# A change to a kernel

A Trainium2 kernel in raw Bass. Each change is traced through the code before it is run; then its result is given, and at the end why.

## The inputs

From the reference program:

~~~python
kernel_name = 'mk_adaln_ffn_d1_seqx_r4_1af548'
~~~

The reference program's inputs, by name, type and shape:

~~~text
x: float32 [64, 64, 256]
cond_1024: float32 [64, 256]
L0_cond_gate_w: float32 [768, 4]
L0_cond_gate_b: float32 [4]
L0_cond_time_w: float32 [256, 8]
L0_cond_time_b: float32 [8]
L0_cond_ew1: float32 [4, 256, 1024]
L0_cond_eb1: float32 [4, 1024]
L0_cond_ew2: float32 [4, 1024, 256]
L0_cond_eb2: float32 [4, 256]
L0_cond_sw1: float32 [256, 1024]
L0_cond_sb1: float32 [1024]
L0_cond_sw2: float32 [1024, 256]
L0_cond_sb2: float32 [256]
L0_ffn_index_b: int32 [512]
L0_ffn_index_t: int32 [512]
L0_ffn_sw1: float32 [128, 256]
L0_ffn_sb1: float32 [128]
L0_ffn_sw2: float32 [128, 256]
L0_ffn_sb2: float32 [128]
L0_ffn_sw3: float32 [256, 128]
L0_ffn_sb3: float32 [256]
L0_ffn_s_ln_g: float32 [128]
L0_ffn_s_ln_b: float32 [128]
L0_ffn_sg_w: float32 [1, 256]
L0_ffn_sg_b: float32 [1]
L0_ffn_eg_w: float32 [8, 256]
L0_ffn_eg_b: float32 [8]
L0_ffn_exp_bias: float32 [8]
L0_ffn_ew1: float32 [8, 128, 256]
L0_ffn_eb1: float32 [8, 128]
L0_ffn_ew2: float32 [8, 128, 256]
L0_ffn_eb2: float32 [8, 128]
L0_ffn_ew3: float32 [8, 256, 128]
L0_ffn_eb3: float32 [8, 256]
L0_ffn_sel_ln_g: float32 [128]
L0_ffn_sel_ln_b: float32 [128]
~~~

## The kernel

This version passes the check below. Parts that the changes do not touch are left out, as marked.

~~~python
from contextlib import ExitStack, contextmanager
import concourse.bass as bass
from concourse import mybir
F32 = mybir.dt.float32
F16 = mybir.dt.float16
I32 = mybir.dt.int32
ACT = mybir.ActivationFunctionType
ALU = mybir.AluOpType
AX = mybir.AxisListType
P = 128
NB, NT, D = 64, 64, 256
TOK = NB * NT
H = 1024
E, SH = 4, 4
DB, HB = D // P, H // P
# ... lines 16 to 19 left out
NS = TOK // CH
# ... lines 21 to 31 left out
NSLOT = -(-(NR * SLOTS + sum(LEAD)) // 4) * 4
# ... lines 33 to 36 left out
XC = TOK + SEG + 2
WE = 8192
FE, FH, M = 8, 128, 512
MG = M // P
EPS = 1e-5
ROUND = 12582912.0
NJ = FE + 1
# ... lines 44 to 46 left out
MGX = MG + 1
MX = MGX * P
FC = 512
NQ = TOK // FC
# ... lines 51 to 55 left out
def program(nc, a):
    with ExitStack() as ctx:
        def sb(name, shape, dt=F32):
            return ctx.enter_context(nc.sbuf_tensor(name, shape, dt))
        def sem(name):
            return ctx.enter_context(nc.semaphore(name))
# ... lines 62 to 68 left out
        ident = sb("ident", [P, P])
        onesm = sb("onesm", [P, P])
# ... lines 71 to 74 left out
        w3e = sb("w3e", [P, FE, D])
# ... lines 76 to 78 left out
        vals = sb("vals", [P, MG, 4], F16)
# ... lines 80 to 91 left out
        f4 = sb("f4", [P, 16, MG])
        kint = sb("kint", [P, 2, MG], I32)
        gams = sb("gams", [P, 2])
        W32 = W[:, :].bitcast(F32)
        ws32 = W32[:, WE // 2:WE]
        x32 = W32[:, WE:WE + DB * TOK].rearrange("p (d t) -> p d t", d=DB)
        xtok = X[:, :, 1:1 + TOK].rearrange("p k (b t) -> p k b t", t=NT)
        acols = acc[:, :, 0:NB * BS].rearrange("p k (b s) -> p k b s", s=BS)
        atok = acols[:, :, :, 1:1 + NT]
        lent = acc[:, 0, 10 * CB * BS:10 * CB * BS + 16 * NB]
        gsum = lent[:, 0:6 * NB].rearrange("p (d r b) -> p d r b", d=DB, r=3)
        gin = lent[:, 6 * NB:12 * NB].rearrange("p (k b) -> p k b", b=NB)
        cond = lent[:, 12 * NB:14 * NB].rearrange("p (d b) -> p d b", d=DB)
# ... lines 105 to 111 stand in the diff
        gcol = prep[:, 1936:1936 + MGX].bitcast(I32)
        slate = acc[:, :, NS1 * CB * BS:NB * BS]
        trow = acc[0:1, 0, 14 * CB * BS:14 * CB * BS + NSLOT]
        G = lease[0:NB, 0:28 * E].rearrange("p (n e) -> p n e", e=E)
        lead_at = lease[0:NB, 200:200 + E]
        gcnt = lease[0:NB, 28 * E:28 * E + E * NCNT].rearrange("p (e n) -> p e n", n=NCNT)
        gw = lease[:, 208:208 + 3 * DB * E].rearrange("p (k e) -> p k e", e=E)
        tw = lease[:, 232:232 + 2 * DB * E].rearrange("p (k e) -> p k e", e=2 * E)
        c0b = lease[:, :]
# ... lines 121 to 127 stand in the diff
        siota = xsw[:, 2 * NSLOT:4 * NSLOT].bitcast(F32)
        betm = xsw[:, 4 * NSLOT:4 * NSLOT + 2 * FE * FE].bitcast(F32).rearrange("p (e f) -> p e f", f=FE)
        yw = ytmp[:, :, :, :].rearrange("p a b c -> p (a b c)")
        lhs = yw[:, 0:260].bitcast(F16).rearrange("p (u k c) -> p u k c", u=2, k=2)
        lval = yw[:, 260:390]
        pair = yw[:, 390:390 + 2 * 12].rearrange("p (n u) -> p n u", u=2)
        srow = yw[0:1, 512:512 + NSLOT]
        fa = yw[0:1, 0:NSLOT]
        ps1 = [ctx.enter_context(nc.psum_tensor(f"ps_hidden{j}", [P, 512], F32)) for j in range(4)]
        psy2 = ctx.enter_context(nc.psum_tensor("ps_out", [P, 2, 512], F32))
        psy = [psy2[:, j, :] for j in range(2)]
        psg = ctx.enter_context(nc.psum_tensor("ps_small", [P, 512], F32))
        pst = ctx.enter_context(nc.psum_tensor("ps_turn", [P, 512], F32))
# ... lines 141 to 159 left out
        x_high = sem("x_high")
        r_split = sem("r_split")
        const_ready = sem("const_ready")
        x_staged = sem("x_staged")
        l1_done = sem("l1_done")
        h32_ready = sem("h32_ready")
        h_hi = sem("h_hi")
        h_ready = sem("h_ready")
        y_done = sem("y_done")
        y_taken = sem("y_taken")
        y_free = sem("y_free")
        summed_all = sem("summed_all")
# ... lines 172 to 178 stand in the diff
        pack_mm, rows_ready = sem("pack_mm"), sem("rows_ready")
        w3_in, vg_ready, v_hi, v_taken = sem("w3_in"), sem("vg_ready"), sem("v_hi"), sem("v_taken")
        ce_mm, ce_made, ce8_out, gcol_out = sem("ce_mm"), sem("ce_made"), sem("ce8_out"), sem("gcol_out")
        c0_mm, c0_ready = sem("c0_mm"), sem("c0_ready")
        xc_in = [sem(f"xc_in{q}") for q in range(2)]
        xc_out = [sem(f"xc_out{q}") for q in range(2)]
        xc_made = sem("xc_made")
        dv = sem("dv")
        cond_exp = sem("cond_exp")
        gate_in = sem("gate_in")
        gate_mm = sem("gate_mm")
        gate_log = sem("gate_log")
# ... lines 191 to 210 left out
        def half_w2(c):
            at = SH * WE + 4096 + c * 1024
            src = ws32[:, 2048 + c * 1024:3072 + c * 1024]
            return (a["sw2"][c * 512:(c + 1) * 512, :].rearrange("(k p) d -> p k d", p=P),
                    src.rearrange("p (k d) -> p k d", d=D), src, W[:, at:at + 1024], W[:, at + 2048:at + 3072], WS)
# ... lines 216 to 261 left out
        CR, GR = 3, 6
# ... lines 263 to 277 left out
        ce8 = yw[0:FE, 3 * D:4 * D]
        stf = stage[:, :, :].rearrange("p a b -> p (a b)")
        ctab = stf[0:1, 0:MX].bitcast(I32)
# ... lines 281 to 294 left out
        rstd = stf[:, 836:836 + NQ * MG]
        tms = stf[:, 868:868 + 2 * MG]
        qms = stf[:, 876:876 + 2 * MG]
        sums2 = stf[:, 884:884 + NQ * MG]
        roots2 = stf[:, 916:916 + NQ * MG]
        epss = stf[:, 948:949]
        ohT = stf[0:FE, 1024:1024 + P]
# ... lines 302 to 329 left out
        def centre_bank(n):
            return (ps1[3][:, :], ps1[2][:, :], psy[0][:, 0:P])[n]
        def last_bank(j):
            bank = (ps1[3][:, :], ps1[2][:, :], psy[0], pst[:, :], psg[:, :])[j // 2]
            return bank[:, j % 2 * D:(j % 2 + 1) * D]
        def row_bank(k, n):
            pair = (ps1[0], ps1[1]) if k in (5, 7) else (pst, psg)
# ... lines 337 to 353 left out
        def stage2_loads(sp):
            def rows_in(j):
                s = (NPIECE + j) % 2
                if j < 2:
                    sp.wait_ge(r_split, NPIECE - 1 + j)
                else:
                    sp.wait_ge(xc_out[s], 16 * (j // 2))
                sp.dma_start(stage[:, s, :].rearrange("p (n d) -> p n d", d=D),
                             a["xR"][j * FC:(j + 1) * FC, :].rearrange("(n p) d -> p n d", p=P)) \
                    .then_inc(xc_in[s], 16)
            def rows_out(j):
                s = (NPIECE + j) % 2
                sp.wait_ge(xc_made, j + 1)
                sp.dma_start(a["xc"][j], stage[:, s, :]).then_inc(xc_out[s], 16)
            rows_in(0)
            for j in range(1, NQ):
                rows_in(j)
                rows_out(j - 1)
# ... lines 372 to 377 stand in the diff
            sp.wait_ge(gcol_out, 16)
            sp.dma_start(ctab, a["gcols"].unsqueeze(0)).then_inc(misc_in, 16)
            for dst, src in ((rwr, a["rw"]), (rb, a["rb"].partition_broadcast(P)),
                             (eb, a["eb"].partition_broadcast(P))):
                sp.dma_start(dst, src).then_inc(misc_in, 16)
            sp.wait_ge(ce8_out, 16)
            sp.wait_ge(summed_all, 1)
            for k in range(NQ):
                if k == NQ - 1:
                    sp.wait_ge(late_done, 2)
                sp.dma_start(xw[:, :, k * D:(k + 1) * D],
                             a["xc"][k].rearrange("p (n d) -> p n d", d=D)).then_inc(x_rows_in[k], 16)
                if k == 1:
                    sp.dma_start(fwr, a["fw"]).then_inc(fwr_in, 16)
                    sp.dma_start(w3s, a["w3t"][:, 0:D]).then_inc(w3s_in, 16)
                    sp.dma_start(ce8, a["ce8"]).then_inc(ce8_in, 16)
            out = a["out"].rearrange("(k n p) d -> p k n d", p=P, n=MG)
            for k in range(NQ):
                for h in range(2):
                    sp.wait_ge(row_done, 2 * k + h + 1)
                    sp.dma_start(out[:, k, 2 * h:2 * h + 2, :],
                                 xw[:, 2 * h:2 * h + 2, k * D:(k + 1) * D]).then_inc(out_done, 16)
            sp.wait_ge(out_done, 16 * NH)
        def stage2_act(act):
            def c_high(k):
# ... lines 403 to 406 left out
                nc.scalar.activation(halves(k, 0), summed(k), ACT.Copy).then_inc(c_hi, 1)
# ... lines 408 to 413 left out
            def square(k):
                act.wait_ge(c_done, k + 1)
                for n in range(MG):
                    i = nc.scalar.activation(sq[:, k % 2, n * P:(n + 1) * P], psy[k % 2][:, n * P:(n + 1) * P],
                                             ACT.Square, accum_out=sums2[:, k * MG + n:k * MG + n + 1])
                i.then_inc(sq_ready, 1)
            def g_high(k):
# ... lines 421 to 423 left out
                nc.scalar.activation(ghl[:, k % GR, 0, :], g32[:, k % 2, :], ACT.Copy,
# ... lines 425 to 437 left out
            def gcentre(g, n):
                act.wait_ge(gcen_done, g * 3 + (n + 1))
                j0, j1 = PARTS[n][0], PARTS[n][0] + PARTS[n][1]
                for lo, hi, gain in ((0, 1, 0), (1, 4, 1)) if n == 0 else ((j0, j1, 1),):
                    nc.scalar.activation(gcg32[:, lo * P:hi * P], centre_bank(n)[:, (lo - j0) * P:(hi - j0) * P],
                                         ACT.Copy, scale=gam[:, gain:gain + 1])
                cols = slice(PARTS[n][0] * P, (PARTS[n][0] + PARTS[n][1]) * P)
                nc.scalar.activation(sqg[:, cols], centre_bank(n), ACT.Square).then_inc(gsq_ready, 1)
            def root(q):
                act.wait_ge(sq_ready, 2 * q + 6)
                two = slice((2 * q + 4) * MG, (2 * q + 6) * MG)
# ... lines 449 to 489 left out
        def stage2_pe(pe, output_late):
            pe.wait_ge(const2_ready, 1)
            def first(k):
                pe.wait_ge(c_hi, k + 1)
                for which in range(2):
# ... lines 495 to 497 left out
                    for xp, wp in ((0, 0), (0, 1), (1, 0)):
                        if which == 0 and xp == 1:
                            pe.wait_ge(c_lo, k + 1)
                        for db in range(DB):
                            mm = pe.matmul(ps1[which][:, :], fw(wp, which, db), chl[:, k % CR, 2 * xp + db, :],
                                           start=(n == 0), stop=(n == 5))
                            n += 1
                    mm.then_inc(ab_done[which], 1)
            def centre(k):
# ... lines 507 to 511 left out
                for n in range(MG):
                    for part in range(2):
                        mm = pe.matmul(psy[k % 2][:, n * P:(n + 1) * P], ghl[:, k % GR, part, n * P:(n + 1) * P], Cm,
                                       start=(part == 0), stop=(part == 1))
                mm.then_inc(c_done, 1)
            def second(k):
# ... lines 518 to 523 left out
                for n in range(MG):
                    for i, (gp, vp) in enumerate(((0, 0), (0, 1), (1, 0))):
                        mm = pe.matmul(row_bank(k, n), ghl[:, k % GR, gp, n * P:(n + 1) * P], V0[:, vp, :],
                                       start=(i == 0), stop=(i == 2))
                mm.then_inc(u_done, 1)
# ... lines 529 to 533 left out
            def gfirst(g, s):
                if s >= 2:
                    pe.wait_ge(gg_made, g * 5 + (s - 1))
                for j in range(SETS[s][0], SETS[s][0] + SETS[s][1]):
                    for which in range(2):
                        for db in range(DB):
                            mm = pe.matmul(product(which, j), fwg(j, which, db), cgT[:, db, :],
                                           start=(db == 0), stop=(db == DB - 1))
                mm.then_inc(gab_done, 1)
            def turn_hot(g):
                pe.wait_ge(hot2_ready, g + 1)
                pe.wait_ge(gg_made, g * 5 + 4)
                pe.transpose(ps1[3][0:FE, 0:P], roh, ident[:, :]).then_inc(hot_turned, 1)
# ... lines 547 to 555 left out
            def gvariance(g):
                pe.wait_ge(gsq_ready, g * 3 + 3)
                for j in range(NJ):
                    mm = pe.matmul(psy[0][:, D + j:D + j + 1], sqg[:, j * P:(j + 1) * P], onesm[:, 0:1],
                                   start=True, stop=True)
                mm.then_inc(gvar_mm, 1)
            def pick(g):
                pe.wait_ge(sq_ready, NQ)
                pe.matmul(psy[1][:, D:2 * D], ohT, ce8, start=True, stop=True).then_inc(pick_mm, 1)
            def gsecond(g, lo=0, hi=NJ):
                if lo == 0:
                    pe.wait_ge(gsq_ready, g * 3 + 2)
                for j in range(lo, hi):
# ... lines 569 to 572 left out
                    w = w3s if j == 0 else w3e[:, j - 1, :]
                    mm = pe.matmul(last_bank(j), gcg32[:, j * P:(j + 1) * P], w, start=True, stop=True)
                    if j % 2 == 1 or j == NJ - 1:
                        mm.then_inc(gu_done, 1)
# ... lines 577 to 619 left out
        def stage2_dve(dve, link, late_store):
# ... lines 621 to 636 left out
            def late_roots(q):
                two = slice(2 * q * MG, (2 * q + 2) * MG)
                dve.wait_ge(root_made, q - 1)
                link(nc.vector.reciprocal(rstd[:, two], roots2[:, two]))
            def rows(k):
# ... lines 642 to 645 left out
                for n in range(MG):
                    row = xw[:, n, k * D:(k + 1) * D]
                    i = nc.vector.scalar_tensor_tensor(row, row_bank(k, n), rstd[:, k * MG + n:k * MG + n + 1], row,
# ... lines 649 to 685 left out
            def take_hot(g):
                dve.wait_ge(hot_turned, g + 1)
                nc.vector.tensor_copy(ohT, ps1[3][0:FE, 0:P]).then_inc(hot_taken, 1)
            def weights(g):
# ... lines 690 to 694 left out
                glink(nc.vector.scalar_tensor_tensor(moe, c0b, rm[:, 3:4], xg, ALU.mult, ALU.add))
                glink(nc.vector.tensor_scalar(rse, roh, rm[:, 4:5], None, ALU.mult))
            def groots_in(g):
                dve.wait_ge(gvar_mm, g + 1)
                nc.vector.tensor_scalar(tmg, psy[0][:, D:D + NJ], 1.0 / FH, EPS, ALU.mult,
# ... lines 700 to 706 left out
            def picked(g):
                dve.wait_ge(pick_mm, g + 1)
                nc.vector.tensor_scalar(moe2, psy[1][:, D:2 * D], rm[:, 4:5], None, ALU.mult).then_inc(moe_step[1], 1)
# ... lines 710 to 782 left out
        def stage2_pool(pool, link):
            pool.wait_ge(rows_ready, 1)
            link(nc.gpsimd.tensor_scalar(Cm32, ident[:, :], -1.0 / FH, None, ALU.add))
            link(nc.gpsimd.tensor_copy(Cm, Cm32))
            nc.gpsimd.memset(epss, EPS * WS * WS)
            nc.gpsimd.iota(io8, pattern=[[1, FE]], base=-FE, channel_multiplier=0,
# ... lines 789 to 807 left out
            def roots(q):
                taken = [q * 14]
                def link(i):
                    taken[0] += 1
                    i.then_inc(root_step, 1)
                    pool.wait_ge(root_step, taken[0])
                pool.wait_ge(sq_ready, 2 * q + 2)
                two = slice(2 * q * MG, (2 * q + 2) * MG)
# ... lines 816 to 824 left out
            def scatter(g):
                pool.wait_ge(moe_ready, g + 1)
                nc.gpsimd.indirect_dma_start(
                    out=a["out"], out_offset=bass.IndirectOffsetOnAxis(ap=sid[:, g:g + 1], axis=0),
                    in_=moe, in_offset=None, bounds_check=TOK - 1, oob_is_err=False).then_inc(scat_done, 16)
# ... lines 830 to 857 left out
        def _(sp):
            for n, (dram, place, *_) in enumerate(opening):
                sp.dma_start(place, dram).then_inc(start_in[n], 16)
                if n == 1:
                    for dst, src in ((b1[:, :], a["b1"]), (b2[:, :], a["b2"])):
                        sp.dma_start(dst, src).then_inc(first_in, 16)
            for q in range(1, 8):
                sp.dma_start(x32[:, :, q * 512:(q + 1) * 512],
                             a["xT"][:, :, q * 512:(q + 1) * 512]).then_inc(x_in[q], 16)
            for dst, src in ((gw, a["gate_w"].rearrange("(k p) e -> p k e", p=P)),
                             (tw, a["time_w"].rearrange("(k p) e -> p k e", p=P)),
                             (gb[:, :], a["gate_b"].partition_broadcast(NB)),
                             (tb[:, :], a["time_b"].partition_broadcast(NB)),
                             (fb1[:, :], a["fb1"]), (fb2[:, :], a["fb2"]), (gam[:, :], a["gam"]), (bet[:, :], a["bet"])):
                sp.dma_start(dst, src).then_inc(small_in, 16)
# ... lines 873 to 879 stand in the diff
                if n >= 2:
                    sp.wait_ge(r_split, n - 1)
                src = piece_src(n)
                dst = stage[:, n % 2, 0:piece_size(n)]
                if len(src.shape) == 3:
                    dst = dst.rearrange("p (h d) -> p h d", d=D)
                sp.dma_start(dst, src).then_inc(wr_in[n % 2], 16)
            sp.wait_ge(ce_made, 1)
            sp.dma_start(a["ce8"], ce8w).then_inc(ce8_out, 16)
            stage2_loads(sp)
        @block.scalar
        def _(act):
            def open_high(start, end):
                for n in range(start, end):
                    src, hi, lo, scale = opening[n][2:]
                    act.wait_ge(start_in[n], 16)
                    nc.scalar.activation(hi, src, ACT.Copy, scale=scale).then_inc(start_hi, 1)
# ... lines 897 to 911 left out
            def store(g, parity):
                act.wait_ge(y_done, g + 1)
                for db in range(DB):
                    i = nc.scalar.activation(
                        atok[:, db, bass.ds(g * CB, CB), :],
                        psy[parity][:, db * CH:(db + 1) * CH].rearrange("p (b t) -> p b t", t=NT),
                        ACT.Identity, bias=b2[:, SH * DB + db:SH * DB + db + 1], scale=1.0 / WS)
                i.then_inc(y_taken, 1)
            def high_piece(e, k):
                act.wait_ge(wr_in[k % 2], e * 32 + 16 * (k // 2 + 1))
                at = k * 1024 + (2048 if k >= 2 else 0)
                nc.scalar.activation(W[:, bass.ds(e * WE + at, 1024)], stage[:, k % 2, :], ACT.Copy,
                                     scale=WS).then_inc(hi_ready, 1)
            def high_f0():
                act.wait_ge(wr_in[0], 16 * (2 * E + 1))
                nc.scalar.activation(F0[:, 0:512], stage[:, 0, 0:512], ACT.Copy, scale=WS).then_inc(hi_ready, 1)
            def high_x(q):
                act.wait_ge(x_in[q], 16)
                src, hi, lo = x_piece(q)
                nc.scalar.activation(hi, src, ACT.Copy).then_inc(x_high, 1)
# ... lines 932 to 957 left out
                high_piece(n // 4, n % 4)
                gelus(g, SH, js=(2, 3))
                high_piece((n + 1) // 4, (n + 1) % 4)
                store(g - 1, (g - 1) % 2)
                if g < 9:
                    high_piece((n + 2) // 4, (n + 2) % 4)
            act.wait_ge(gate_log, 1)
            nc.scalar.activation(G[:, 4, :], G[:, 2, :], ACT.Exp, bias=G[:, 3, 0:1]).then_inc(gate_exp, 1)
            act.wait_ge(gain_ready, 1)
            for g in range(9, NS1 - 1):
                gelus(g + 1, SH)
                store(g, g % 2)
# ... lines 970 to 978 stand in the diff
                act.wait_ge(y_done, n + (NS1 + 1))
                if not (isinstance(n, int) and n < 2):
                    act.wait_ge(y_free, n - 1)
                for db in range(DB):
                    i = nc.scalar.activation(
                        ytmp[:, bass.ds(parity, 1), db, 0:size].rearrange("p o c -> p (o c)"),
                        psy2[:, bass.ds(parity, 1), db * size:(db + 1) * size].rearrange("p o c -> p (o c)"),
                        ACT.Identity, bias=b2[:, bass.ds(e * DB + db, 1)], scale=1.0 / WS)
                i.then_inc(y_taken, 1)
            act.wait_ge(slots_ready, 1)
            for e in range(E):
                gelus(NS1 + e, e, LEAD[e] * SEG)
# ... lines 991 to 1009 left out
        def _(pe):
            def hidden(g, e, rhs, size=CH):
                first = isinstance(g, int) and g == 0
                for j in range(4):
# ... lines 1014 to 1017 left out
                    for k in range(2):
# ... lines 1019 to 1021 left out
                        for wp, xp in ((0, 0), (0, 1), (1, 0)):
                            for db in range(DB):
                                mm = pe.matmul(out, w1(e, wp, db, hb), rhs(xp, db),
                                               start=(n == 0), stop=(n == 5))
                                n += 1
                    mm.then_inc(l1_done, 1)
# ... lines 1028 to 1036 left out
            def output(g, e, parity, size=CH, between=None):
# ... lines 1038 to 1040 left out
                for db in range(DB):
# ... lines 1042 to 1045 left out
                    for hb in range(HB):
                        for wp, hp in ((0, 0), (0, 1), (1, 0)):
                            h = hbuf[:, bass.ds(parity, 1), hp, hb, 0:size].rearrange("p o c -> p (o c)")
                            mm = pe.matmul(out, w2(e, wp, hb, db), h, start=(n == 0), stop=(n == 3 * HB - 1))
                            n += 1
                mm.then_inc(y_done, 1)
            pe.wait_ge(zeros_ready, 1)
            for n in range(WARM):
                pe.matmul(pst[:, :], zeros[:, 0:P], zeros, start=True, stop=True)
# ... lines 1055 to 1071 left out
            for k in range(3 * DB):
                pe.matmul(psg[0:NB, 0:E], gin[:, k, :], gw[:, k, :], start=(k == 0), stop=(k == 3 * DB - 1))
            for k in range(DB):
                mm = pe.matmul(psg[0:NB, 8:8 + 2 * E], silc[:, k, :], tw[:, k, :], start=(k == 0), stop=(k == DB - 1))
            mm.then_inc(gate_mm, 1)
            hidden_shared(10)
            output(9, SH, 1)
            pe.wait_ge(sel_ready, 1)
            pe.matmul(psg[0:NB, 0:E], tri[0:NB, 0:NB], G[:, 9, :], start=True, stop=True)
            pe.matmul(psg[0:NB, 8:8 + E], onesm[0:NB, 0:NB], G[:, 9, :], start=True, stop=True).then_inc(rank_mm, 1)
            hidden_shared(11)
            pe.wait_ge(rows_known, 1)
            pe.matmul(psg[:, 64:64 + 12 * E], ident2, G[:, 15:27, :].rearrange("p n e -> p (n e)"),
                      start=True, stop=True).then_inc(rows_doubled, 1)
            output(10, SH, 0)
            for u in range(2):
                if u == 1:
                    pe.wait_ge(w3_in, 4 * 16)
                    pe.wait_ge(vg_ready, 1)
# ... lines 1091 to 1098 stand in the diff
                              start=(u == 0 and part == 0), stop=(u == 1 and part == 1))
                for part in range(2):
                    mm = pe.matmul(pst[:, 0:NSLOT], lhs[:, u, part, 1:1 + P], hot[:, u, :],
                                   start=(u == 0 and part == 0), stop=(u == 1 and part == 1))
                mm.then_inc(tab_mm, 1)
            hidden_shared(12)
            pe.wait_ge(v_taken, 1)
            pe.wait_ge(ce_made, 1)
            output(11, SH, 1)
# ... lines 1108 to 1115 stand in the diff
                pe.wait_ge(x_staged, e + 1)
                hidden(NS1 + e, e, lambda xp, db: xs[:, e % 2, 2 * xp + db, 0:size], size)
            def output_lead(e):
                output(NS1 + e, e, e % 2, LEAD[e] * SEG)
            lead(0)
            output(NS1 - 1, SH, 1)
# ... lines 1122 to 1132 stand in the diff
                both = f4[:, 2:4, :].rearrange("p n g -> p (n g)")
                pe.matmul(psg[:, 0:2 * MG], tri[:, :], both, start=True, stop=True)
                pe.matmul(psg[:, 2 * MG:4 * MG], onesm[:, :], both, start=True, stop=True).then_inc(place_mm, 1)
            def pack():
                pe.wait_ge(place_ready, 1)
                for j in range(MGX):
                    for g in range(MG):
                        mm = pe.matmul(psg[:, 16 + 4 * j:20 + 4 * j], oh16[:, g, j * P:(j + 1) * P], vals[:, g, :],
                                       start=(g == 0), stop=(g == MG - 1))
                mm.then_inc(pack_mm, 1)
            more = pe.alloc_register("more_chunks")
            def step(r, before, between=None):
                e = expert_of(r)
                hidden_expert(r, r % 2, e)
                if r == 0:
# ... lines 1148 to 1155 stand in the diff
            def tab_value(at):
                return pe.value_load(tab[0:1, NR * ROW + at:NR * ROW + at + 1], min_val=0, max_val=1)
            e = None
            for r in range(NRMIN - 1):
                e = step(r, e, pack if r == 20 else None)
                if r == 15:
                    count = chunk_count(pe)
                    limit = pe.to_reg(count)
                if r == 16:
                    parity = tab_value(1)
                if r == 17:
                    other = tab_value(3)
# ... lines 1168 to 1182 left out
            late = last + (R0 + 1)
            def hidden_late(n):
                at = 1 + TOK - (NL - n) * CH
                hidden(late + n, SH, lambda xp, db: X[:, 2 * xp + db, at:at + CH])
            def output_late(n):
                output(late + n, SH, other if n == 0 else parity)
# ... lines 1189 to 1192 left out
            pe.wait_ge(h32_ready, late * 4 + 6)
            stage2_pe(pe, output_late)
        @block.vector
        def _(dve):
            steps = [0]
            def link(i):
                steps[0] += 1
                i.then_inc(dv, 1)
                dve.wait_ge(dv, steps[0])
            def open_low(start, end):
                for n in range(start, end):
                    src, hi, lo, scale = opening[n][2:]
                    dve.wait_ge(start_hi, n + 1)
                    if scale == 1.0:
                        i = nc.vector.tensor_tensor(lo, src, hi, ALU.subtract)
                    else:
                        i = nc.vector.scalar_tensor_tensor(lo, src, scale, hi, ALU.mult, ALU.subtract)
# ... lines 1210 to 1212 left out
            def splits(g, parity, size=CH, js=range(4)):
                if not (isinstance(g, int) and g < 2):
                    dve.wait_ge(y_done, g - 1)
                for j in js:
                    dve.wait_ge(h32_ready, g * 4 + (j + 1))
                    src = h32[:, j, 0:2 * size].rearrange("p (k t) -> p k t", k=2)
                    hi, lo = (hbuf[:, bass.ds(parity, 1), part, 2 * j:2 * j + 2, 0:size]
                              .rearrange("p o k t -> p (o k) t") for part in range(2))
                    nc.vector.tensor_copy(hi, src).then_inc(h_hi, 1)
                    dve.wait_ge(h_hi, g * 4 + (j + 1))
                    nc.vector.tensor_tensor(lo, src, hi, ALU.subtract).then_inc(h_ready, 1)
# ... lines 1224 to 1241 left out
            def low_x(q):
                dve.wait_ge(x_high, q)
                src, hi, lo = x_piece(q)
                nc.vector.tensor_tensor(lo, src, hi, ALU.subtract).then_inc(x_split, 1)
# ... lines 1246 to 1291 left out
            link(nc.vector.tensor_tensor(G[:, 0, :], psg[0:NB, 0:E], gb[:, :], ALU.add))
            link(nc.vector.tensor_tensor(G[:, 1, :], psg[0:NB, 8:8 + E], tb[:, 0:E], ALU.add))
            link(nc.vector.tensor_tensor(G[:, 5, :], psg[0:NB, 8 + E:8 + 2 * E], tb[:, E:2 * E], ALU.add))
# ... lines 1295 to 1321 left out
            nc.vector.tensor_scalar(vg, w30, gams[:, 0:1], None, ALU.mult).then_inc(vg_ready, 1)
            dve.wait_ge(rank_mm, 1)
            link(nc.vector.tensor_copy(G[:, 16, :], psg[0:NB, 0:E]))
            link(nc.vector.tensor_tensor(G[:, 17, :], psg[0:NB, 8:8 + E], G[:, 24, :], ALU.mult))
# ... lines 1326 to 1343 left out
            link(nc.vector.scalar_tensor_tensor(G[:, 26, :], G[:, 22, :], -float(SEG), G[:, 25, :],
                                                ALU.mult, ALU.add))
            nc.vector.tensor_tensor(G[:, 26, :], G[:, 26, :], G[:, 9, :], ALU.mult).then_inc(rows_known, 1)
            dve.wait_ge(rows_doubled, 1)
            doubled = psg[:, 64:64 + 12 * E].rearrange("p (n e) -> p n e", e=E)
            for h in range(2):
                link(nc.vector.tensor_copy(pair[h * NB:(h + 1) * NB, :, :], doubled[h * NB:(h + 1) * NB, :, h:E:2]))
            for u in range(2):
                link(nc.vector.tensor_scalar(hot[:, u, :], siota, pair[:, 7, u:u + 1], None, ALU.is_ge))
                link(nc.vector.scalar_tensor_tensor(hot[:, u, :], siota, pair[:, 8, u:u + 1], hot[:, u, :],
                                                    ALU.is_lt, ALU.mult))
                link(nc.vector.tensor_copy(lval[:, 0:1], pair[:, 11, u:u + 1]))
                link(nc.vector.tensor_copy(lval[:, 1:1 + P], pair[:, 0, u:u + 1].to_broadcast([P, P])))
                link(nc.vector.tensor_copy(lhs[:, u, 0, 0:1 + P], lval[:, 0:1 + P]))
# ... lines 1358 to 1364 stand in the diff
            link(nc.vector.tensor_copy(wrow[:, :], pst[:, 0:NSLOT]))
            link(nc.vector.tensor_tensor(fa, psg[0:1, 0:NSLOT], trow, ALU.add))
            link(nc.vector.scalar_tensor_tensor(fa, psg[0:1, 0:NSLOT], 0.5, fa, ALU.is_gt, ALU.mult))
            link(nc.vector.tensor_tensor(fa, fa, srow, ALU.add))
            tv = tab[:, 0:NR * ROW].rearrange("p (r k) -> p r k", k=ROW)
            link(nc.vector.tensor_copy(lead_tab, fa[:, NR * SLOTS:NSLOT]))
            nc.vector.tensor_copy(tv[:, :, 0:SLOTS],
                                  fa[:, 0:NR * SLOTS].rearrange("p (r j) -> p r j", j=SLOTS)).then_inc(at_ready, 1)
            splits(12, 0)
            dve.wait_ge(at_ready, 1)
            ce = yw[0:1, 0:4 * NR].rearrange("p (k r) -> p k r", k=4)
            for e in range(1, E):
                link(nc.vector.tensor_scalar(ce[:, e, :], siota[0:1, 0:NR], G[0:1, 19, e:e + 1], None, ALU.is_ge))
            link(nc.vector.tensor_tensor(ce[:, 1, :], ce[:, 1, :], ce[:, 2, :], ALU.add))
            link(nc.vector.tensor_tensor(ce[:, 1, :], ce[:, 1, :], ce[:, 3, :], ALU.add))
            link(nc.vector.tensor_copy(tv[:, :, SLOTS], ce[:, 1, :]))
            total, even = G[0:1, 27, 0:1], G[0:1, 27, 1:2]
            link(nc.vector.tensor_tensor(total, G[0:1, 19, E - 1:E], G[0:1, 18, E - 1:E], ALU.add))
            link(nc.vector.tensor_scalar(ce[:, 0, 0:(NR + 1) // 2], siota[0:1, 0:NR:2], total, None, ALU.is_lt))
            link(nc.vector.tensor_reduce(even, ce[:, 0, 0:(NR + 1) // 2], AX.X, ALU.add))
            link(nc.vector.tensor_scalar(even, even, -2.0, 1.0, ALU.mult, ALU.add))
            link(nc.vector.tensor_tensor(even, even, total, ALU.add))
            link(nc.vector.tensor_scalar(total, total, -2.0, None, ALU.add))
            link(nc.vector.tensor_scalar(G[0:1, 27, 2:3], even, -1.0, 1.0, ALU.mult, ALU.add))
# ... lines 1389 to 1394 stand in the diff
                dve.wait_ge(idx_in, 2 * 16)
                for q in range(2):
                    dve.wait_ge(xc_out[q], 16 * (NQ // 2))
                link(nc.vector.tensor_copy(kk, kint[:, :, :]))
                link(nc.vector.tensor_scalar(tt, kk, 0.0, float(NT), ALU.is_lt, ALU.mult))
                link(nc.vector.tensor_tensor(kk, kk, tt, ALU.add))
                link(nc.vector.tensor_scalar(tt, kk, float(NT - 1), None, ALU.is_le))
                link(nc.vector.scalar_tensor_tensor(tt, kk, 0.0, tt, ALU.is_ge, ALU.mult))
                link(nc.vector.tensor_tensor(t0, t0, t1, ALU.mult))
                link(nc.vector.tensor_scalar(f4[:, 13, :], kb, 2.0, None, ALU.mult))
                link(nc.vector.scalar_tensor_tensor(kb, kb, float(NT), kt, ALU.mult, ALU.add))
# ... lines 1406 to 1420 stand in the diff
                link(nc.vector.tensor_tensor(f4[:, 2, :], f4[:, 0, :], f4[:, 1, :], ALU.is_equal))
                link(nc.vector.tensor_scalar(f4[:, 3, :], kb, 0.0, None, ALU.is_lt))
                link(nc.vector.tensor_tensor(f4[:, 3, :], f4[:, 3, :], f4[:, 2, :], ALU.mult))
                link(nc.vector.tensor_scalar(f4[:, 4, :], kb, 2.0 * TOK + 1.0, None, ALU.add))
                link(nc.vector.scalar_tensor_tensor(f4[:, 2, :], f4[:, 4, :], float(NS1 * CH), f4[:, 3, :],
                                                    ALU.is_le, ALU.mult))
                link(nc.vector.tensor_tensor(f4[:, 13, :], f4[:, 13, :], f4[:, 4, :], ALU.add))
                link(nc.vector.tensor_copy(vals[:, :, 0], f4[:, 4, :]))
                link(nc.vector.tensor_copy(vals[:, :, 2], f4[:, 13, :]))
                nc.vector.tensor_tensor(vals[:, :, 1], f4[:, 4, :], vals[:, :, 0], ALU.subtract)
                nc.vector.tensor_tensor(vals[:, :, 3], f4[:, 13, :], vals[:, :, 2], ALU.subtract).then_inc(valid_ready, 1)
            def placed():
                dve.wait_ge(place_mm, 1)
                total, front, rank = f4[:, 5:7, :], f4[:, 7:9, :], f4[:, 9:11, :]
                link(nc.vector.tensor_copy(total, psg[:, 2 * MG:4 * MG].rearrange("p (n g) -> p n g", g=MG)))
                link(nc.vector.memset(front, 0.0))
                for g in range(1, MG):
                    link(nc.vector.tensor_tensor(front[:, :, g:g + 1], front[:, :, g - 1:g], total[:, :, g - 1:g],
                                                 ALU.add))
                link(nc.vector.tensor_tensor(rank, psg[:, 0:2 * MG].rearrange("p (n g) -> p n g", g=MG), front, ALU.add))
                early, every, cut, slot = f4[:, 9, :], f4[:, 10, :], f4[:, 11, :], f4[:, 14, :]
                link(nc.vector.tensor_scalar(cut, early, float(P), None, ALU.min))
                link(nc.vector.scalar_tensor_tensor(slot, every, float(P), cut, ALU.add, ALU.subtract))
                link(nc.vector.scalar_tensor_tensor(cut, early, float(P), f4[:, 2, :], ALU.is_lt, ALU.mult))
# ... lines 1445 to 1447 left out
                link(nc.vector.scalar_tensor_tensor(slot, slot, 1.0, f4[:, 3, :], ALU.add, ALU.mult))
                link(nc.vector.tensor_scalar(slot, slot, -1.0 - MX, None, ALU.add))
                for g in range(MG):
                    i = nc.vector.tensor_scalar(oh16[:, g, :], iot, slot[:, g:g + 1], None, ALU.is_equal)
                i.then_inc(place_ready, 1)
            def listed():
                dve.wait_ge(pack_mm, 1)
                packed = psg[:, 16:16 + 4 * MGX].rearrange("p (g v u) -> p g v u", v=2, u=2)
# ... lines 1456 to 1458 left out
                link(nc.vector.tensor_scalar(f5[:, 1, :], f5[:, 0, :], 0.0, 2.0 * TOK, ALU.is_equal, ALU.mult))
# ... lines 1460 to 1463 left out
                count = f4[0:1, 9:11, 0:1]
                link(nc.vector.tensor_tensor(count, f4[0:1, 5:7, MG - 1:MG], f4[0:1, 7:9, MG - 1:MG], ALU.add))
                few, every, rest = f4[0:1, 9, 0:1], f4[0:1, 10, 0:1], f4[0:1, 11, 0:1]
                link(nc.vector.tensor_scalar(few, few, float(P), None, ALU.min))
                link(nc.vector.scalar_tensor_tensor(rest, every, -float(M), few, ALU.add, ALU.subtract))
                link(nc.vector.tensor_scalar(f4[0:1, 15, :], f4[0:1, 1, :], rest, None, ALU.is_lt))
                link(nc.vector.tensor_reduce(few, f4[0:1, 15, :], AX.X, ALU.add))
# ... lines 1471 to 1503 left out
            def add_const(j):
# ... lines 1505 to 1507 left out
                nc.vector.tensor_tensor(v, v, c0b.unsqueeze(1).to_broadcast([P, MG, D]),
                                        ALU.add).then_inc(xc_made, 1)
            def extra_step(r, parity):
                if r == 2:
                    dve.wait_ge(c0_ready, 1)
# ... lines 1513 to 1519 left out
                if r == 17:
                    compare(2, MG)
# ... lines 1522 to 1540 left out
            nc.vector.memset(f4[0:1, 12, :], 0.0).then_inc(summed_all, 1)
# ... lines 1542 to 1544 left out
        def _(pool):
            steps = [0]
            def link(i):
                steps[0] += 1
                i.then_inc(pool_step, 1)
                pool.wait_ge(pool_step, steps[0])
# ... lines 1551 to 1556 left out
            link(nc.gpsimd.memset(X[:, :, 1 + TOK:XC], 0.0))
            link(nc.gpsimd.memset(onesm[:, :], 1.0))
            link(nc.gpsimd.affine_select(out=ident[:, :], in_=onesm[:, :], compare_op=ALU.is_equal, fill=0.0,
                                         base=0, pattern=[[1, P]], channel_multiplier=-1))
            link(nc.gpsimd.affine_select(out=tri[:, :], in_=onesm[:, :], compare_op=ALU.is_gt, fill=0.0,
# ... lines 1562 to 1576 left out
            count_up(f4[:, 1, :], [[P, MG]], -M, 1)
            for h in range(2):
                link(nc.gpsimd.tensor_copy(ident2[:, h * NB:(h + 1) * NB], ident[0:NB, 0:NB]))
            link(nc.gpsimd.tensor_scalar(mean0, ident[:, :], -1.0 / FH, None, ALU.add))
            link(nc.gpsimd.tensor_scalar(betrep, onesm[:, :], bet[:, 0:1], None, ALU.mult))
            link(nc.gpsimd.memset(betm, 0.0))
            for e in range(FE):
                link(nc.gpsimd.tensor_copy(betm[:, e, e:e + 1], bet[:, 1:2]))
# ... lines 1585 to 1594 left out
            link(nc.gpsimd.tensor_scalar(xtab[:, :], whole, float(TOK), None, ALU.min))
            pool.wait_ge(slots_ready, 1)
            regs = [pool.alloc_register(f"pool_address{j}") for j in range(SLOTS)]
            def stage_columns(r, parity):
                if r == 14:
                    for q in range(2):
                        pool.wait_ge(xc_out[q], 16 * (NQ // 2))
                    nc.gpsimd.iota(iot, pattern=[[1, MX]], base=-MX, channel_multiplier=0,
                                   allow_small_or_imprecise_dtypes=True).then_inc(iot_ready, 1)
                pool.load(regs, xtab[0:1, bass.ds(r * SLOTS, SLOTS)])
                pool.wait_ge(l1_done, r * 4 + (R0 * 4 - 4))
                copy_columns(parity, SLOTS)
            def copy_columns(parity, slots):
                cols = [pool.snap(x, min_val=0, max_val=XC - SEG) for x in regs[0:slots]]
                for j in range(slots):
                    i = nc.gpsimd.tensor_copy(xs[:, parity, :, j * SEG:(j + 1) * SEG],
                                              X[:, :, bass.ds(cols[j], SEG)])
                i.then_inc(x_staged, 1)
            def stage_lead(e):
                pool.load(regs[0:LEAD[e]], xtab[0:1, LEAD_AT[e]:LEAD_AT[e] + LEAD[e]])
                if e >= 2:
                    pool.wait_ge(l1_done, (NS1 + e - 1) * 4)
# ... lines 1617 to 1623 stand in the diff
            for c in (0, BS - 1):
                nc.gpsimd.memset(acols[:, :, 0:NS1 * CB, c:c + 1], 0.0)
            nc.gpsimd.memset(acc[:, :, NB * BS:COLS], 0.0).then_inc(spare_ready, 1)
            stage_lead(2)
            stage_lead(3)
            expert_loops(pool, 0, stage_columns)
            stage2_pool(pool, link)
def kernel(**inputs):
    import numpy as np
    import concourse.bacc as bacc
    from concourse.bass_utils import run_bass_kernel_spmd as run
    v = {k.removeprefix("L0_"): np.asarray(x) for k, x in inputs.items()}
    order = np.r_[0:HEAD, 2 * HEAD:NT, HEAD:2 * HEAD]
    x = v["x"][:, order, :].reshape(TOK, D)
    def rows(*parts):
        return np.concatenate([np.asarray(q).reshape(-1, P) for q in parts], 0).T
    first = np.stack([np.concatenate([v[f"ffn_s{w}"][None], v[f"ffn_e{w}"]]) for w in ("w1", "w2")], 1)
    last = np.concatenate([v["ffn_sw3"][None], v["ffn_ew3"]])
    arrays = {
        "xT": x.T.reshape(DB, P, TOK).transpose(1, 0, 2),
        "xR": x,
        "condT": v["cond_1024"].T.reshape(DB, P, NB).transpose(1, 0, 2),
        "ew1": v["cond_ew1"], "ew2": v["cond_ew2"], "sw1": v["cond_sw1"], "sw2": v["cond_sw2"],
        "b1": rows(v["cond_eb1"], v["cond_sb1"]), "b2": rows(v["cond_eb2"], v["cond_sb2"]),
        "gate_w": v["cond_gate_w"], "gate_b": v["cond_gate_b"],
        "time_w": v["cond_time_w"], "time_b": v["cond_time_b"],
        "index_b4": v["ffn_index_b"].reshape(MG, P).T, "index_t4": v["ffn_index_t"].reshape(MG, P).T,
        "fw": first.reshape(NJ, 2, FH, DB, P).transpose(4, 0, 1, 3, 2).reshape(P, NJ * 2 * DB * FH),
# ... lines 1652 to 1658 stand in the diff
    arrays = {n: np.ascontiguousarray(q) for n, q in arrays.items()}
    nc = bacc.Bacc("TRN2", target_bir_lowering=False, num_devices=1)
    a = {n: nc.dram_tensor(f"in_{n}", q.shape, mybir.dt.from_np(q.dtype), kind="ExternalInput").ap()
         for n, q in arrays.items()}
# ... lines 1663 to 1668 stand in the diff
    got = np.asarray(r.results[0]["out_rows"]).reshape(NB, NT, D)
    return got[:, np.argsort(order), :]
~~~

## The check

Each version is built for the chip and then run in the instruction-level simulator with its race detector on. The run must end, and the outputs must be finite and agree with the reference within bounds. A version can fail by a data race, a semaphore race, a deadlock, NaN or inf, wrong values, a read of memory that it has not written, or a refusal by the build. The simulator fills memory that was never written with NaN and refuses most reads of bytes that still belong to an earlier tile.

## Change 1, to the kernel above

~~~diff
--- before.py
+++ after.py
@@ -105,7 +105,7 @@
         silc = lent[:, 14 * NB:16 * NB].rearrange("p (d b) -> p d b", d=DB)
         prep = stage[:, :, :].rearrange("p a b -> p (a b)")
         iot = prep[:, 0:MX]
-        kdiag = prep[:, MX:MX + M].rearrange("p (g t) -> p g t", g=MG)
+        keyrow = prep[:, MX:MX + M]
         kcmp = prep[:, MX + M:MX + 2 * M]
         oh16 = prep[:, MX:MX + MG * MX // 2].bitcast(F16).rearrange("p (g s) -> p g s", g=MG)
         f5 = prep[:, 1920:1920 + 3 * MGX].rearrange("p (n g) -> p n g", g=MGX)
@@ -121,7 +121,7 @@
         f0w = F0[:, :].bitcast(F32)
         w30, vg, ce8w = f0w[:, 0:D], f0w[:, D:2 * D], f0w[0:FE, D:2 * D]
         late = [acc[:, 1, q * CB * BS:(q + 1) * CB * BS] for q in range(12, 15)]
-        b3e, betrep, mean0, b3s = late[0][0:FE, 0:D], late[1][:, 0:P], late[1][:, P:2 * P], late[2][0:1, 0:D]
+        b3e, betrep, mean0, b3s = late[0][0:FE, 0:D], late[1][:, 0:P], late[1][:, P:2 * P], late[2][:, 0:D]
         ident2 = acc[0:NB, 1, 15 * CB * BS:15 * CB * BS + P]
         xsw = xs[:, :, :, :].rearrange("p a b c -> p (a b c)")
         hot = xsw[:, 0:2 * NSLOT].rearrange("p (u s) -> p u s", u=2)
@@ -172,7 +172,7 @@
         gain_ready = sem("gain_ready")
         hi_ready = sem("hi_ready")
         key_ready = sem("key_ready")
-        key_mm = sem("key_mm")
+        key_out, key_in = sem("key_out"), sem("key_in")
         valid_ready, place_mm, place_ready = sem("valid_ready"), sem("place_mm"), sem("place_ready")
         at_ready = sem("at_ready")
         slots_ready, spare_ready = sem("slots_ready"), sem("spare_ready")
@@ -372,6 +372,11 @@
             rows_out(NQ - 1)
             for s in range(2):
                 sp.wait_ge(xc_out[s], 16 * (NQ // 2))
+            sp.wait_ge(key_ready, 1)
+            sp.dma_start(a["keys"].rearrange("(g p) -> p g", p=P), f4[:, 8, :],
+                         allow_slow_non_contiguous=True).then_inc(key_out, 16)
+            sp.wait_ge(key_out, 16)
+            sp.dma_start(keyrow, a["keys"].partition_broadcast(P)).then_inc(key_in, 16)
             sp.wait_ge(rows_ready, 1)
             sp.dma_start(a["gcols"].rearrange("(g p) -> p g", p=P), gcol,
                          allow_slow_non_contiguous=True).then_inc(gcol_out, 16)
@@ -873,7 +878,7 @@
             sp.dma_start(cond[:, :, :], a["condT"]).then_inc(cond_in, 16)
             sp.dma_start(kint[:, 0, :], a["index_b4"]).then_inc(idx_in, 16)
             sp.dma_start(kint[:, 1, :], a["index_t4"]).then_inc(idx_in, 16)
-            for dst, src in ((w30, a["w3t"][:, 0:D]), (b3s, a["b3s"]), (b3e, a["b3e"]),
+            for dst, src in ((w30, a["w3t"][:, 0:D]), (b3s, a["b3s"].partition_broadcast(P)), (b3e, a["b3e"]),
                              (w3e[:, :, :], a["w3t"][:, D:NJ * D].rearrange("p (j d) -> p j d", d=D))):
                 sp.dma_start(dst, src).then_inc(w3_in, 16)
             for n in range(NPIECE):
@@ -970,9 +975,6 @@
                 if g == 10:
                     act.wait_ge(ce_mm, 1)
                     nc.scalar.activation(V0[:, 0, :], psy[1][:, D:2 * D], ACT.Copy).then_inc(v_hi, 1)
-                    nc.scalar.activation(ce8w, psy[1][0:FE, 0:D], ACT.Copy).then_inc(ce_made, 1)
-            act.wait_ge(c0_mm, 1)
-            nc.scalar.activation(c0b, psg[:, D:2 * D], ACT.Copy).then_inc(c0_ready, 1)
             def expert_of(eng, r):
                 return eng.value_load(tab[0:1, bass.ds(r * ROW + SLOTS, 1)], min_val=0, max_val=E - 1)
             def bias(n, e, parity, size):
@@ -1091,8 +1093,9 @@
                     pe.wait_ge(y_taken, 10)
                     pe.matmul(psy[1][:, D:2 * D], mean0, vg, start=True, stop=True)
                     for f in range(FE):
-                        pe.matmul(psy[1][0:FE, 0:D], betm[:, f, :], w3e[:, f, :], start=(f == 0), stop=False)
-                    pe.matmul(psy[1][0:FE, 0:D], ident[0:FE, 0:FE], b3e, start=False, stop=True).then_inc(ce_mm, 1)
+                        mm = pe.matmul(psy[1][0:FE, 0:D], betm[:, f, :], w3e[:, f, :],
+                                       start=(f == 0), stop=(f == FE - 1))
+                    mm.then_inc(ce_mm, 1)
                 pe.wait_ge(hot_ready, u + 1)
                 for part in range(2):
                     pe.matmul(psg[0:1, 0:NSLOT], lhs[:, u, part, 0:1], hot[:, u, :],
@@ -1108,8 +1111,7 @@
             hidden_shared(13)
             output(12, SH, 0)
             pe.wait_ge(slots_ready, 1)
-            pe.matmul(psg[:, D:2 * D], betrep, w30, start=True, stop=False)
-            pe.matmul(psg[:, D:2 * D], onesm[0:1, :], b3s, start=False, stop=True).then_inc(c0_mm, 1)
+            pe.matmul(psg[:, D:2 * D], betrep, w30, start=True, stop=True).then_inc(c0_mm, 1)
             pe.wait_ge(r_split, 4 * E)
             def lead(e):
                 size = LEAD[e] * SEG
@@ -1122,11 +1124,6 @@
             for e in range(1, E):
                 lead(e)
                 output_lead(e - 1)
-            def key():
-                pe.wait_ge(key_ready, 1)
-                for g in range(MG):
-                    mm = pe.matmul(pst[:, g * P:(g + 1) * P], onesm[:, :], kdiag[:, g, :], start=True, stop=True)
-                mm.then_inc(key_mm, 1)
             def place():
                 pe.wait_ge(valid_ready, 1)
                 pe.wait_ge(c0_ready, 1)
@@ -1148,8 +1145,6 @@
                     output_lead(E - 1)
                 else:
                     output(r + (R0 - 1), before, (r - 1) % 2, RC, between)
-                if r == 14:
-                    key()
                 if r == 18:
                     place()
                 return e
@@ -1358,7 +1353,7 @@
                 nc.vector.tensor_tensor(lhs[:, u, 1, 0:1 + P], lval[:, 0:1 + P], lhs[:, u, 0, 0:1 + P],
                                         ALU.subtract).then_inc(hot_ready, 1)
             dve.wait_ge(v_hi, 1)
-            dve.wait_ge(ce_made, 1)
+            nc.vector.tensor_tensor(ce8w, psy[1][0:FE, 0:D], b3e, ALU.add).then_inc(ce_made, 1)
             nc.vector.tensor_tensor(V0[:, 1, :], psy[1][:, D:2 * D], V0[:, 0, :], ALU.subtract).then_inc(v_taken, 1)
             splits(11, 1)
             dve.wait_ge(tab_mm, 2)
@@ -1389,6 +1384,8 @@
             link(nc.vector.tensor_copy(tab[:, NR * ROW:NR * ROW + 2], G[0:1, 27, 0:2]))
             nc.vector.tensor_copy(tab[:, NR * ROW + 3:NR * ROW + 4], G[0:1, 27, 2:3]).then_inc(slots_ready, 1)
             splits(13, 1)
+            dve.wait_ge(c0_mm, 1)
+            nc.vector.tensor_tensor(c0b, psg[:, D:2 * D], b3s, ALU.add).then_inc(c0_ready, 1)
             kb, kt, t0, t1 = (f4[:, n, :] for n in (8, 9, 10, 11))
             kk, tt = f4[:, 8:10, :], f4[:, 10:12, :]
             def index():
@@ -1406,15 +1403,13 @@
                 for edge, move in ((HEAD, NT - 2 * HEAD), (2 * HEAD, HEAD - NT)):
                     link(nc.vector.tensor_scalar(t1, kt, float(edge), float(move), ALU.is_ge, ALU.mult))
                     link(nc.vector.tensor_tensor(kb, kb, t1, ALU.add))
-                link(nc.vector.scalar_tensor_tensor(kb, kb, -2.0 * TOK, t0, ALU.add, ALU.mult))
-                for g in range(MG):
-                    i = nc.vector.tensor_scalar(kdiag[:, g, :], ident[:, :], kb[:, g:g + 1], None, ALU.mult)
-                i.then_inc(key_ready, 1)
+                nc.vector.scalar_tensor_tensor(kb, kb, -2.0 * TOK, t0, ALU.add, ALU.mult).then_inc(key_ready, 1)
+                dve.wait_ge(key_ready, 1)
             def compare(lo, hi):
-                dve.wait_ge(key_mm, 1)
+                dve.wait_ge(key_in, 16)
                 dve.wait_ge(iot_ready, 1)
                 for m in range(lo, hi):
-                    link(nc.vector.scalar_tensor_tensor(kcmp, pst[:, :], kb[:, m:m + 1], iot[:, MX - M:MX],
+                    link(nc.vector.scalar_tensor_tensor(kcmp, keyrow, kb[:, m:m + 1], iot[:, MX - M:MX],
                                                         ALU.is_equal, ALU.mult))
                     link(nc.vector.tensor_reduce(f4[:, 0, m:m + 1], kcmp, AX.X, ALU.min))
             def valid():
@@ -1617,7 +1612,7 @@
                 copy_columns(e % 2, LEAD[e])
             stage_lead(0)
             stage_lead(1)
-            pool.wait_ge(c0_mm, 1)
+            pool.wait_ge(c0_ready, 1)
             link(nc.gpsimd.memset(slate, 0.0))
             for db in range(DB):
                 nc.gpsimd.tensor_scalar(slate[:, db, :], slate[:, db, :], b2[:, SH * DB + db:SH * DB + db + 1], None, ALU.add)
@@ -1652,7 +1647,7 @@
         "w3t": last.transpose(2, 0, 1).reshape(P, NJ * D),
         "fb1": rows(v["ffn_sb1"], v["ffn_eb1"]), "fb2": rows(v["ffn_sb2"], v["ffn_eb2"]),
         "gam": rows(v["ffn_s_ln_g"], v["ffn_sel_ln_g"]), "bet": rows(v["ffn_s_ln_b"], v["ffn_sel_ln_b"]),
-        "b3s": v["ffn_sb3"].reshape(1, D), "b3e": v["ffn_eb3"],
+        "b3s": v["ffn_sb3"], "b3e": v["ffn_eb3"],
         "rw": np.concatenate([v["ffn_sg_w"], v["ffn_eg_w"]]).T.reshape(DB, P, 9).transpose(1, 0, 2),
         "rb": np.concatenate([v["ffn_sg_b"], v["ffn_eg_b"]]), "eb": v["ffn_exp_bias"],
     }
@@ -1663,6 +1658,7 @@
     a["out"] = nc.dram_tensor("out_rows", (TOK, D), F32, kind="ExternalOutput").ap()
     a["xc"] = nc.dram_tensor("moved_rows", (NQ, P, MG * D), F32, kind="Internal").ap()
     a["ce8"] = nc.dram_tensor("expert_rows", (FE, D), F32, kind="Internal").ap()
+    a["keys"] = nc.dram_tensor("row_keys", (M,), F32, kind="Internal").ap()
     a["gcols"] = nc.dram_tensor("gather_columns", (MX,), I32, kind="Internal").ap()
     program(nc, a)
     r = run(nc, [{f"in_{n}": q for n, q in arrays.items()}], core_ids=[0])
~~~

### Trace

1. The hunks in order.
   - `kdiag` becomes `keyrow = prep[:, MX:MX + M]`, same bytes.
   - `b3s` widens from partition 0 to 128 partitions of `late[2]`.
   - `key_mm` becomes `key_out`, `key_in`.
   - SP stores `f4[:, 8, :]` to `keys` and loads it broadcast into `keyrow`.
   - The `b3s` load is broadcast.
   - ACT loses the `ce8w` copy and the `c0b` copy with its `c0_mm` wait.
   - PE drops the `b3e` matmul (psy[1]), the `b3s` matmul (psg) and `key()` (pst).
   - DVE makes `ce8w` by adding `b3e`, and `c0b` by adding `b3s`.
   - `index` ends at `key_ready`; `compare` waits `key_in` and reads `keyrow`.
   - Pool waits `c0_ready` before `slate`.
   - The host passes `b3s` as a vector, and DRAM `keys` of 512 floats is new.

2. Layout of the key. The old matmul of ones with a diagonal gave column g*128+t the value kb[t, g]. The store `"(g p) -> p g"` puts kb[p, g] at g*128+p. For g=0, p=5 that is element 5; g=2, p=5 is 261; g=3, p=127 is 511. The broadcast load gives each partition all 512 values, so the comparison sees the same numbers.

3. Is `f4[:, 8, :]` complete and stable while SP reads it? The last write of `kb` carries `.then_inc(key_ready, 1)`, and SP waits for 1. DVE waits on it too, which replaces the `link`. The next printed write of row 8 is the memset of `front = f4[:, 7:9, :]` in `placed`, after `compare`, which waits `key_in` at 16. The load is issued after `key_out` reached 16, so the store has finished reading by then. The Trainium skill's page "DMA: Bandwidth & Descriptors" says that only the full 16 shows landed data and that one queue does not order dependent DMAs. `sp.wait_ge(key_out, 16)` is exactly that wait for the DRAM round trip. Both semaphores carry one DMA each, so no partial counts mix.

4. Who else holds `keyrow`'s bytes? With MX = 5*128 = 640, it covers stage words 640 to 1151; `iot` is 0 to 639, `kcmp` 1152 to 1663, `f5` starts at 1920. Row stores from both stage slots end at xc_out = 16*4 each, and SP waits both before the key transfer. The row loads were consumed by DVE before `xc_made`, which precedes each store. Pool writes `iot` at r=14 beside it, disjoint. `oh16` covers `keyrow` later, but `placed` follows the linked comparisons on DVE. No overlap stays open.

5. Can SP hang there? `key_ready` needs `index`, which needs idx_in 32 and both xc_out at 64; SP has already issued those stores. `rows_ready` comes later on DVE, past `compare`, so SP reaches the key load first. The removed PE `key()` leaves no increment that another printed line needs. pst is no longer read by DVE at this point, which only removes a bank access.

6. `ce8w` on DVE. The first operand is psy[1][0:8, 0:256] in PSUM, the second `b3e` in SBUF, both starting at partition 0, output fp32 in SBUF: one PSUM tensor input, legal by the Trainium skill's page "PSUM — Partial Sum Buffer". Has `b3e` landed? PE waits w3_in 64, issues the products, increments `ce_mm`; ACT waits it, increments `v_hi`; DVE waits `v_hi`. The chain closes it. The accumulation starts at f=0 and stops at f=7; the finished mean0 product in the other columns loses only its bits, not its data.

7. Bank conflict on psy[1]? ACT reads columns D:2D before `v_hi`, DVE reads only afterwards. PE `output(11, SH, 1)` waits both `v_taken` and `ce_made`. `ce8w` aliases `vg`, whose PE reader precedes `ce_mm`. SP reads `ce8w` after `ce_made`.

8. Does a store overwrite `b3e` too early? It sits in acc chunk 12, k=1. ACT `store(12)` needs y_done 13, from PE's output(12), which follows the PE wait on `ce_made`. Pool's edge memsets there follow `c0_ready`, later still. Ordered.

9. `c0b` on DVE. After `splits(13, 1)` DVE waits `c0_mm`. PE gets there after hidden 13, output 12 and `slots_ready`; those need splits 12 and ACT's gelus and stores, none waiting on DVE's next instruction. `c0b` covers G: its last printed reader is the copy that increments `slots_ready`, which PE waits before `c0_mm`. Hence the write is behind it. `extra_step` at r=2 still waits `c0_ready`, ahead of `add_const`.

10. psg and `b3s` lifetimes. The next PE writes into psg are `place()`, after `c0_ready`, and `pack`. `b3s` lies in acc[:, 1, chunk 14], inside `slate`; the Pool memset now waits `c0_ready`, after the DVE read. With the old `c0_mm` wait this would have raced. `trow` is in k=0, and `ident2` starts at chunk 15; D=256 fits in a chunk of CB*BS, since CH is 256 tokens. Other users of partitions 1 to 127 there are not printed.

11. Does the removed ACT wait on `c0_mm` free anything? `high_f0` writes F0 columns 0:512, the bytes of `w30`, which the c0 product reads. Its call is left out. Between the removed lines and the lead loop none stands; after `gelus(NS1, 0, ...)` ACT has seen l1_done of lead 0, which PE issues behind the c0 product. The Trainium skill's "TensorE: Matmul & The Clock Gate" says matmuls complete in program order, so that position is ordered. No printed line shows a write earlier than that.

12. Does Pool's longer wait make a cycle? stage_lead(0) and (1) precede it, so PE leads 0 and 1 can run; DVE reaches `c0_ready` without Pool's later work. Values are the same sums in fp32 up to rounding. `b3s` as (256,) broadcast gives [128, 256], matching `gate_b`'s form.

13. Every traced suspicion closes. The riskiest new access is DVE's read of `b3s` inside `slate`, closed by `pool.wait_ge(c0_ready, 1)`; the DRAM key round trip is closed by `sp.wait_ge(key_out, 16)`. Left-out lines on F0 and acc keep a small doubt. The forecast is a pass.

Verdict before the run: it passes the check (chance of passing: 87 in 100).

### Result

The version passed the check. It also gave the right result on a Trainium2 chip.

## Why change 1 passed

A near version failed with a data race:

~~~text
PsumBankConflict: PSUM bank conflict (core 0): Activation READ(ps_out) and the earlier DVE READ(ps_out) both use PSUM bank 5, partitions 0-31, and nothing orders them: the earlier instruction is DVE instruction #215 and engine Activation is only synchronized with DVE instructions through #208.
Prior Instruction I-24918 : DVE TensorTensor wait:S[ce_mm]>=1 out=[dt.float32@F0_set+256:[[512, 8], [1, 256]]] in=[dt.float32@ps_out_set+512:[[1024, 8], [1, 256]], dt.float32@acc_set+7640:[[8944, 8], [1, 256]]] op=AluOpType.add  update:S[ce_made]++1
[cut]
~~~

From that version to this one:

~~~diff
--- before.py
+++ after.py
@@ -1353,7 +1353,6 @@
                 nc.vector.tensor_tensor(lhs[:, u, 1, 0:1 + P], lval[:, 0:1 + P], lhs[:, u, 0, 0:1 + P],
                                         ALU.subtract).then_inc(hot_ready, 1)
-            dve.wait_ge(ce_mm, 1)
+            dve.wait_ge(v_hi, 1)
             nc.vector.tensor_tensor(ce8w, psy[1][0:FE, 0:D], b3e, ALU.add).then_inc(ce_made, 1)
-            dve.wait_ge(v_hi, 1)
             nc.vector.tensor_tensor(V0[:, 1, :], psy[1][:, D:2 * D], V0[:, 0, :], ALU.subtract).then_inc(v_taken, 1)
             splits(11, 1)
~~~

The weak spot is `psy[1]`, one PSUM bank with two readers. ACT copies columns `D:2*D` into `V0[:, 0, :]`; DVE now adds `b3e` to columns `0:D` of partitions 0 to 7. PE's `ce_mm` releases ACT, and would release DVE just as early. The columns differ, but the Trainium skill's PSUM page states that two engines on one bank and quadrant collide, reads against reads included.

What keeps it right is `dve.wait_ge(v_hi, 1)` before the add: `v_hi` is incremented by the ACT copy itself, so DVE enters the bank after ACT has left.

The near version had `dve.wait_ge(ce_mm, 1)` there and took `v_hi` only after the add. Its message names that pair: the DVE TensorTensor with `wait:S[ce_mm]>=1` and the Activation READ of ps_out, bank 5, partitions 0-31. Before the change ACT made both copies on its own queue, and DVE waited for `v_hi` and `ce_made` before reading.

The new wait also covers `b3e`: `w3_in` at 64, then `ce_mm`, then `v_hi`. PE enters the bank again only after `v_taken` and `ce_made`.

The trace in hindsight. Step 7 decided it: ACT reads before `v_hi`, DVE only afterwards, PE after both increments. Step 13 ranked the `b3s` read inside `slate` as riskiest, while the near version broke at the access of step 7. Step 5 places `rows_ready` after `compare` without a printed increment. Step 11 assumes the wait inside `gelus`, whose body is left out, and the call of `high_f0` is unseen. Steps 8 and 10 use chunk sizes and `NS1` from left-out lines; the message's offset 7640 and row 8944 fit chunks of 264. The simulator's pass settles the doubts about SP and F0 for its rules; the right result on the chip is one outcome, not a proof of order.

To carry over. When a PSUM read moves to another engine, check every other engine that the same matmul semaphore releases into that bank and quadrant, even for reads of disjoint columns, and find the wait that lies before the moved read.
